# A change to a kernel

A Trainium2 kernel in Tile. Each change is traced through the code before it is run; then its result is given, and at the end why.

## The inputs

From the reference program:

~~~python
kernel_name = 'mk_sandwich_d1_jaxref_r4_343e3b'
_drawn_inputs = setup_inputs
def setup_inputs(seed: int=0):
    np.random.seed(seed)
    _w = jnp.asarray
    def _L0_attn_setup():
        import jax, jax.numpy as jnp
        import numpy as np
        H = 16
        G = 4
        THETA = 10000.0
        def _rope(x, cos, sin):
            x0 = x[..., ::2]
            x1 = x[..., 1::2]
            r0 = x0 * cos - x1 * sin
            r1 = x0 * sin + x1 * cos
            return jnp.stack([r0, r1], axis=-1).reshape(x.shape)
        key = jax.random.key(seed)
        ks = jax.random.split(key, 5)
        B, S, D = (2, 512, 256)
        return {'x': jax.random.normal(ks[0], (B, S, D), jnp.float32), 'Wq': jax.random.normal(ks[1], (D, D), jnp.float32) * 0.02, 'Wk': jax.random.normal(ks[2], (D, D // G), jnp.float32) * 0.02, 'Wv': jax.random.normal(ks[3], (D, D // G), jnp.float32) * 0.02, 'Wo': jax.random.normal(ks[4], (D, D), jnp.float32) * 0.02}
    _L0_attn_in = _L0_attn_setup()
    def _L0_ffn_setup():
        import jax, jax.numpy as jnp
        import numpy as np
        THRESH_FACTOR = 0.7
        def ternary_quantize(w):
            delta = THRESH_FACTOR * jnp.mean(jnp.abs(w))
            return jnp.where(w > delta, 1.0, jnp.where(w < -delta, -1.0, 0.0)).astype(w.dtype)
        key = jax.random.key(seed)
        k1, k2, k3 = jax.random.split(key, 3)
        B, S, D_IN, D_OUT = (8, 1024, 256, 256)
        inp = {'input': jax.random.normal(k1, (B, S, D_IN), dtype=jnp.float32), 'weight': jax.random.normal(k2, (D_OUT, D_IN), dtype=jnp.float32) * (1.0 / np.sqrt(D_IN)), 'alpha': jnp.ones((1,), dtype=jnp.float32), 'bias': jax.random.normal(k3, (D_OUT,), dtype=jnp.float32) * (1.0 / np.sqrt(D_IN))}
        return inp
    _L0_ffn_in = _L0_ffn_setup()
    _d = {'L0_attn_x': _L0_attn_in['x'], 'L0_attn_Wq': _L0_attn_in['Wq'], 'L0_attn_Wk': _L0_attn_in['Wk'], 'L0_attn_Wv': _L0_attn_in['Wv'], 'L0_attn_Wo': _L0_attn_in['Wo'], 'L0_ffn_weight': _L0_ffn_in['weight'], 'L0_ffn_alpha': _L0_ffn_in['alpha'], 'L0_ffn_bias': _L0_ffn_in['bias']}
    _x0 = _d['L0_attn_x']
    _d['L0_attn_x'] = jax.random.normal(jax.random.fold_in(jax.random.key(seed), 1), (8, 1024, 256), dtype=_x0.dtype)
    del _x0
    return _d
def setup_inputs(seed=0):
    import zlib
    import numpy as np
    out = dict(_drawn_inputs(seed))
    spreads = {}
    factors = {'L0_attn_Wq': 3.738, 'L0_attn_Wk': 3.697, 'L0_ffn_bias': 8.0}
    for name, (base, spread) in spreads.items():
        noise = np.random.default_rng([zlib.crc32(name.encode()), seed]).standard_normal(out[name].shape)
        drawn = base * np.exp(spread * noise) if base else spread * noise
        out[name] = jnp.asarray(drawn.astype(out[name].dtype))
    for name, factor in factors.items():
        out[name] = (out[name] * factor).astype(out[name].dtype)
    return out
~~~

## The kernel

This version passes the check below. Parts that the changes do not touch are left out, as marked.

~~~python
from contextlib import ExitStack
import concourse.bass as bass
import concourse.tile as tile
from concourse import mybir
from concourse.masks import make_identity
from concourse._compat import with_exitstack
F32 = mybir.dt.float32
F32R = mybir.dt.float32r
AF = mybir.ActivationFunctionType
ALU = mybir.AluOpType
AX = mybir.AxisListType
PSUM = bass.MemoryType.PSUM
DRAM = bass.MemoryType.DRAM
P = 128
H = 16
HKV = 4
G = H // HKV
HD = 16
UT = 4
UQ = UT * P
# ... lines 21 to 23 left out
def kernel_body(
    ctx: ExitStack,
# ... lines 26 to 41 left out
):
    nc = tc.nc
    B, S, D = x.shape
    DK = HKV * HD
    ROT = D + DK
    QKV = ROT + DK
    ND = D // P
    NK = S // P
    UPB = S // UQ
    NU = B * UPB
# ... lines 52 to 69 stand in the diff
        t = xp.tile([P, UT, D], F32, tag=tag, name=f"{tag}_{u}", bufs=bufs)
        src = x[b, half * UQ : (half + 1) * UQ, :].rearrange("(t p) d -> p t d", p=P)
        for ts in (slice(0, 2), slice(2, 4)) if u == 0 else (slice(0, 4),):
            nc.sync.dma_start(out=t[:, ts, :], in_=src[:, ts, :])
        return t
    x_sb = {0: load_x(0, "x", 2)}
# ... lines 76 to 83 left out
    nc.scalar.copy(ident_r, ident)
    wqkv = tailp.tile([P, ND, QKV], F32, tag="hl0", name="wqkv")
    for src, lo, n in ((w_q, 0, D), (w_k, D, DK), (w_v, ROT, DK)):
# ... lines 87 to 90 left out
    cos_k_sb = const.tile([P, NK, DK // 2], F32, name="cos_k_sb")
    sin_k_sb = const.tile([P, NK, DK], F32, name="sin_k_sb")
    nc.sync.dma_start(out=cos_k_sb, in_=cos_k)
    nc.sync.dma_start(out=sin_k_sb, in_=sin_k)
    fill_d = dram.tile([2, 32 * P], F32, tag="fill", name="fill_d", bufs=1)
    for half in range(UPB):
        tok = slice(half * UQ, (half + 1) * UQ)
        nc.sync.dma_start(out=cos_q_sb[:, tok], in_=cos_q[:, tok])
        nc.sync.dma_start(out=sin_q_sb[:, tok], in_=sin_q[:, tok])
        if half == 0:
            nc.sync.dma_start(out=fill_d.rearrange("i (p c) -> p i c", p=32), in_=fill)
            x_sb[1] = load_x(1, "x", 2)
    cos_kt_sb, sin_kt_sb = (const.tile([P, UPB, P], F32, name=f"{n}_kt_sb") for n in ("cos", "sin"))
    nc.sync.dma_start(out=cos_kt_sb, in_=cos_kt)
    nc.sync.dma_start(out=sin_kt_sb, in_=sin_kt)
    bias_bc = const.tile([P, D], F32, name="bias_bc")
# ... lines 107 to 109 left out
    k_st, v_aug, q_st = [], [], []
    for i in range(2):
        q_st.append(const.tile([P, G, 2, UQ], F32R, name=f"q_st{i}"))
    for i in range(3):
        k_st.append(const.tile([P, 2, S], F32R, name=f"k_st{i}"))
        v_aug.append(const.tile([P, NK, HKV, 32], F32, name=f"v_aug{i}"))
    def fill_rows(st, value, lo, n):
        flat = "p c t -> p (c t)" if len(st.shape) == 3 else "p j c t -> p (j c t)"
        for a in range(2):
            dst = st[64 * a + lo : 64 * a + lo + n].bitcast(F32).rearrange(flat)
            width = dst.shape[1]
            nc.sync.dma_start(
                out=dst, in_=fill_d[value : value + 1, 0:width].to_broadcast([n, width])
            )
    def fill_constant_parts(i):
        if i > 0:
            fill_rows(k_st[i], 1, NROW, 64 - NROW)
        nc.gpsimd.memset(v_aug[i], 1.0)
    def split_hi(eng, hi, src):
        if eng is nc.gpsimd:
            eng.tensor_scalar(hi, src, 1.0, 0.0, ALU.mult, ALU.add)
        else:
            nc.scalar.copy(hi, src)
    def split_lo(eng, lo, src, hi):
        eng.tensor_tensor(lo, src, hi.bitcast(F32), ALU.subtract)
    def split(eng, hi, lo, src, hi_eng=None):
        split_hi(hi_eng or eng, hi, src)
        split_lo(eng, lo, src, hi)
    def parts_of(w, name):
        return [const.tile(list(w.shape), F32R, name=name + l) for l in "hl"]
    def by_pairs(w):
# ... lines 141 to 153 stand in the diff
        ffn["ones"] = work.tile([P, P], F32, tag="qt", name="ones", bufs=1)
        nc.gpsimd.memset(ffn["ones"], 1.0)
        ffn["w"] = tailp.tile([P, ND, D], F32, tag="a0", name="fw")
        nc.sync.dma_start(out=ffn["w"], in_=ffn_w.rearrange("(c p) d -> p c d", p=P))
    def add_up():
        part = ffn["part"] = small.tile([P, 1], F32, tag="part", name="part")
        nc.vector.tensor_reduce(part, ffn["w"], AX.XY, ALU.add, apply_absolute_value=True)
    def threshold():
        tot = psum([P, 1], "tot")
        nc.tensor.matmul(tot, ffn["ones"], ffn["part"], start=True, stop=True)
        delta = ffn["delta"] = small.tile([P, 2], F32, tag="delta", name="delta")
        for i, sign in enumerate((1.0, -1.0)):
            nc.scalar.mul(delta[:, i : i + 1], tot, sign / (D * D))
    def ternarize():
        fw, delta = ffn["w"], ffn["delta"]
        nc.gpsimd.tensor_scalar(delta, delta, THRESH_FACTOR, 0.0, ALU.mult, ALU.add)
        up = ffn["up"] = tailp.tile([P, ND, D], F32, tag="a1", name="up")
        down = tailp.tile([P, ND, D], F32, tag="x10", name="down")
# ... lines 172 to 174 left out
    def transpose_ternary():
        pt = psum([P, ND, D], "pt_w")
        for oc in range(ND):
            for dc in range(ND):
                nc.tensor.transpose(
                    pt[:, dc, oc * P : (oc + 1) * P], ffn["up"][:, oc, dc * P : (dc + 1) * P], ident
                )
        nc.scalar.copy(wt, pt)
    def ln_stats(src):
        n = src.shape[1]
# ... lines 185 to 190 left out
        sc = small.tile([P, 2, 2], F32, tag="lnsc", name="lnsc")[:, :, :n]
        nc.gpsimd.tensor_scalar(sc[:, 1, :], mv[:, :, 1], EPS, 1.0, ALU.add, ALU.mult)
        nc.gpsimd.tensor_tensor(sc[:, 1, :], sc[:, 1, :], mhalf[:, :n], ALU.pow)
        nc.gpsimd.tensor_scalar(sc[:, 0, :], mv[:, :, 0], -1.0, 0.0, ALU.mult, ALU.add)
        return mv, sc
    def ln_apply(eng, dst, src, stats):
        mv, sc = stats
        for t in range(src.shape[1]):
            if eng is nc.scalar:
                eng.activation(dst[:, t, :], src[:, t, :], AF.Identity, bias=sc[:, 0, t : t + 1])
                eng.mul(dst[:, t, :], dst[:, t, :], sc[:, 1, t : t + 1])
                continue
            eng.tensor_scalar(
                dst[:, t, :],
                src[:, t, :],
                sc[:, 0, t : t + 1] if eng is nc.gpsimd else mv[:, t, 0:1],
                sc[:, 1, t : t + 1],
                ALU.add if eng is nc.gpsimd else ALU.subtract,
                ALU.mult,
            )
    def transposed(src, tag, name, copy=nc.scalar.copy):
        pt = psum([P, ND, 2 * P], f"pt_{name}", F32R)
# ... lines 213 to 217 left out
        dst = work.tile([P, ND, 2 * P], F32R, tag=tag, name=name, bufs=2 if tag[0] == "x" else 1)
        copy(dst, pt.bitcast(F32))
        return dst
    TERMS = ((0, 0), (0, 1), (1, 0))
    def chunk(part, c):
        return part[c] if isinstance(part, list) else part[:, c]
    def product(out, left, right, terms=TERMS):
        steps = [(i, j, c) for i, j in terms for c in range(ND)]
        for k, (i, j, c) in enumerate(steps):
            nc.tensor.matmul(
                out,
                chunk(left[i], c),
                chunk(right[j], c),
                start=(k == 0),
                stop=(k == len(steps) - 1),
            )
    def columns(parts, lo, n=P):
        return [part[:, :, lo : lo + n] for part in parts]
# ... lines 236 to 241 left out
    class Project:
        def __init__(self, u, eng):
# ... lines 244 to 252 left out
            else:
                self.xn = [
                    tailp.tile([P, 2, D], F32, tag=f"xn{p}", name=f"xn_{u}_{p}") for p in range(2)
                ]
                self.xs = [
                    [ep.tile([P, 2, D], F32R, tag="e", name=f"xs_{u}_{p}_{l}") for l in range(2)]
                    for p in range(2)
                ]
        def stats(self, p):
            self.sc[p] = ln_stats(x_sb[self.u][:, 2 * p : 2 * p + 2, :])
        def norm(self, p, eng=None):
            src = x_sb[self.u][:, 2 * p : 2 * p + 2, :]
            ln_apply(eng or self.eng, self.xn[p], src, self.sc[p])
# ... lines 266 to 274 left out
        def x(self, p, l):
            self.xt[p, l] = transposed(self.xs[p][l], f"xt{l}", f"xt{l}_{self.u}_{p}")
        def kv(self, p):
            if p == 0:
                self.pkv = psum([P, UQ], f"pkv_{self.u}")
            xt = [self.xt[p, l] for l in range(2)]
            product(self.pkv[:, self.tokens(p)], columns(wqkv_s, D, 2 * DK), xt)
            if p == 1:
                self.kv_t = qkp.tile([P, UQ], F32, tag="kv_t", name=f"kv_t_{self.u}")
                nc.scalar.copy(self.kv_t, self.pkv)
        def v(self):
            lo = 0 if self.u < 2 else DK
            pt = psum([P, UT, P], f"ptv_{self.u}")
            for t in range(UT):
                src = self.kv_t[lo:, t * P : (t + 1) * P]
                nc.tensor.transpose(pt[:, t, lo:], src, ident[lo:, lo:])
            if lo == 0:
                self.k_rot = qkp.tile([P, UT, DK], F32, tag="k_rot", name=f"k_rot_{self.u}")
                nc.scalar.copy(self.k_rot, pt[:, :, :DK])
            if self.u == 0:
                self.split_q(0, (0,))
            nc.scalar.copy(
                v_aug[self.b % 3][:, self.half * UT : (self.half + 1) * UT, :, 0:HD],
                pt[:, :, DK:].rearrange("p t (r d) -> p t r d", d=HD),
            )
        def rotate_k(self):
            eng, ts = self.eng, slice(self.half * UT, (self.half + 1) * UT)
            rot = self.k_rot
            t2 = work.tile([P, UT, DK], F32, tag="t2k", name=f"t2k_{self.u}", bufs=1)
# ... lines 304 to 308 left out
            cos = cos_k_sb[:, ts].unsqueeze(3).to_broadcast([P, UT, DK // 2, 2])
            eng.tensor_tensor(pairs, pairs, cos, ALU.mult)
            eng.tensor_tensor(rot, rot, t2, ALU.add)
        def split_k(self):
            self.k_parts = qkp.tile([P, UT, 2, DK], F32R, tag="k_parts", name=f"ks_{self.u}")
            hi, lo = (self.k_parts[:, :, l] for l in range(2))
            split(self.eng, hi, lo, self.k_rot, nc.scalar)
        def k(self):
            pt = psum([P, UQ], f"ptk_{self.u}", F32R)
            for t in range(UT):
                nc.tensor.transpose(
                    pt[:, t * P : (t + 1) * P],
                    self.k_parts[:, t].rearrange("p l d -> p (l d)"),
                    ident_r,
                )
            self.hl["k"] = ep.tile([P, UQ], F32R, tag="e", name=f"hlk_{self.u}")
# ... lines 325 to 332 stand in the diff
            src = d_k.rearrange("(m e) (g t) -> e g m t", e=2, t=P)
            for e in range(2):
                nc.sync.dma_start(out=self.k_rot[:, e, :], in_=src[e])
        def kt(self):
            rotate(
                self.eng, self.k_rot, cos_kt_sb[:, self.half], sin_kt_sb[:, self.half],
                work.tile([P, 2, P], F32, tag="t2k", name=f"t2k_{self.u}", bufs=1),
            )
            hl = qkp.tile([P, 2, 2, P], F32R, tag="k_parts", name=f"ks_{self.u}")
            split(self.eng, hl[:, 0], hl[:, 1], self.k_rot)
            dk = self.dk = dram.tile([2, DK, UQ], F32, tag="dk", name=f"dk_{self.u}")
            dst = dk.rearrange("l (m e) (g t) -> l e g m t", e=2, t=P)
            for l in range(2):
# ... lines 346 to 358 stand in the diff
            eng = eng or self.eng
            ts = slice(self.half * UQ + 2 * p * P, self.half * UQ + 2 * (p + 1) * P)
            rot = self.q_rot[:, :, self.tokens(p)]
            t2 = work.tile([P, 2, 2 * P], F32, tag="t2", name=f"t2_{self.u}_{p}", bufs=1)
            rotate(eng, rot, cos_q_sb[:, ts], sin_q_sb[:, ts], t2)
        def split_q(self, p, parts=(0, 1), eng=None, hi_eng=None):
            if "q" not in self.hl:
                self.hl["q"] = qkp.tile([P, 2, 2, UQ], F32R, tag="hl", name=f"hlq_{self.u}")
            eng, src = eng or self.eng, self.q_rot[:, :, self.tokens(p)]
            hi, lo = (self.hl["q"][:, l, :, self.tokens(p)] for l in range(2))
            if 0 in parts:
# ... lines 370 to 377 stand in the diff
            dq[self.u] = dram.tile([2, D, UQ], F32, tag="dq", name=f"dq_{self.u}")
            rows = dq[self.u].rearrange("l (b c i e) t -> l c b i (e t)", c=2, e=2, i=HD // 2)
            for l in range(2):
                for c in range(2):
                    src = self.hl["q"][64 * c : 64 * (c + 1), l].rearrange("p e t -> p (e t)")
                    nc.sync.dma_start(out=rows[l, c], in_=src.bitcast(F32))
        def stack_keys(self):
            keys = slice(self.half * UQ, (self.half + 1) * UQ)
            src = self.dk.rearrange("l (r a d) t -> a l d r t", a=2, d=HD)
            for a in range(2):
                for band, l in enumerate((0, 0, 1)):
                    row = 64 * a + HD * band
                    nc.sync.dma_start(
                        out=k_st[self.b % 3][row : row + HD, :, keys].bitcast(F32), in_=src[a, l]
                    )
    def row_pickers():
# ... lines 394 to 398 left out
        half = small.tile([P, P // 2], F32, tag="half", name="half", bufs=1)
        nc.vector.tensor_tensor(half, ident[:, : P // 2], ident[:, P // 2 :], ALU.add)
        eye = half.rearrange("p (a j d) -> p j a d", a=2, j=G)
        for e in range(2):
            for band, l in enumerate((0, 1, 0)):
                rows = sel[:, l, e].rearrange("p j (a b d e) -> p j a b d e", a=2, e=2, d=HD // 2)
                nc.vector.tensor_copy(rows[:, :, :, band, :, e], eye)
        eye = ident.rearrange("p (l r a d) -> p l r a d", l=2, r=2, a=2)
        for band, l in enumerate((0, 0, 1)):
            rows = selk.rearrange("p r (a b d) -> p r a b d", a=2, d=HD)
            nc.vector.tensor_copy(rows[:, :, :, band, :], eye[:, l])
        shift = const.tile([P, 1], F32, name="shift")
        rows = ident.rearrange("p (a d) -> p a d", a=2)[:, :, NROW:]
        nc.vector.tensor_reduce(shift, rows, AX.XY, ALU.add)
        nc.vector.tensor_scalar(shift, shift, -1.0, None, ALU.mult)
        low = const.tile([8 * UT, 1], F32, name="low")
        rows = ident[: 8 * UT, : 8 * UT].rearrange("p (a l x) -> p a l x", a=2, l=2)[:, :, 1]
        nc.vector.tensor_reduce(low, rows, AX.XY, ALU.add)
        nc.vector.tensor_scalar(low, low, -1.0, None, ALU.mult)
        return sel, selk, shift, low
    class PickRows:
        def __init__(self, sels):
            self.sel, self.selk, self.shift = sels[:3]
        def k(self, u, r):
            ps = psum([P, UQ], f"pk_{u}_{r}")
            nc.tensor.matmul(ps, self.selk[:, r], projects[u].hl["k"], start=True, stop=True)
            nc.scalar.activation(
                k_st[0][:, r, u * UQ : (u + 1) * UQ], ps, AF.Identity, bias=self.shift
            )
        def q(self, j, c, p=None):
            tok = slice(0, UQ) if p is None else slice(2 * p * P, 2 * (p + 1) * P)
            ps = psum([P, UQ], f"pqs_{j}_{c}")[:, tok]
            rows = slice(64 * c, 64 * (c + 1))
            for k, (l, e) in enumerate(((0, 0), (0, 1), (1, 0), (1, 1))):
                nc.tensor.matmul(
                    ps,
                    self.sel[rows, l, e, j, :],
                    projects[0].hl["q"][rows, l, e, tok],
                    start=(k == 0),
                    stop=(k == 3),
                )
            copy = nc.vector.tensor_copy if j == p == 0 else nc.scalar.copy
            copy(q_st[0][:, j, c, tok], ps)
# ... lines 442 to 449 left out
        fill_rows(q_st[u % 2], 0, NROW, 64 - NROW if u == 1 else 2)
    mx = {}
    def block_queries(i, r2=slice(None)):
        u, j = divmod(i, G)
        if u < NU - 1:
            return q_st[u % 2][:, j, r2, :]
# ... lines 456 to 495 stand in the diff
        nc.vector.tensor_reduce(m, halves, AX.X, ALU.max)
    def shift_rows(i):
        m = mhl.pop(i)
        pm = psum([8 * UT, P], f"pm_{i}")
        nc.tensor.transpose(pm, m.rearrange("p a l x -> p (a l x)"), ident)
        mh = work.tile([8 * UT, P], F32R, tag="mh", name=f"mh_{i}")
        nc.scalar.copy(mh, pm)
        mhl[i] = pm, mh
    def shift_low(i):
        pm, mh = mhl.pop(i)
        ml = work.tile([8 * UT, P], F32R, tag="ml", name=f"ml_{i}")
        nc.vector.scalar_tensor_tensor(ml, mh.bitcast(F32), sels[3], pm, ALU.mult, ALU.add)
        n = 4 * UT
        for a in range(2):
            row = 64 * a + NROW
            dst = block_queries(i)[row : row + 2].bitcast(F32)
            if len(dst.shape) == 4:
                dst = dst.rearrange("l j c t -> l (j c) t")
            shifts[i] = nc.sync.dma_start(out=dst, in_=ml[n * a : n * a + n, :].bitcast(F32)).ins
    es, av_ps, av_sb, d_av = {}, {}, {}, {}
    def exp_scores(n, r2, a, sc):
        i, kt = divmod(n, NK)
        queries = block_queries(i, r2)
        rows = slice(64 * a, 64 * a + 64)
        nc.tensor.matmul(
            sc if len(queries.shape) == 2 else sc.rearrange("p (j t) -> p j t", j=G),
            k_st[(i // G // UPB) % 3][rows, r2, kt * P : (kt + 1) * P],
            queries[rows],
# ... lines 524 to 538 stand in the diff
        va = v_aug[(i // G // UPB) % 3]
        if first == 0:
            av_ps[0] = ps_av.tile([P, UQ], F32, tag="av", name=f"av_{i}")
        for kt in range(first // UQ, (end - 1) // UQ + 1):
            lo, hi = max(first - kt * UQ, 0), min(end - kt * UQ, UQ)
            for r in (1, 2, 3, 0):
                nc.tensor.matmul(
                    av_ps[0][32 * r : 32 * r + 32, lo:hi],
                    va[:, kt, r, :],
                    es[i * NK + kt, r // 2, r % 2][:, lo:hi],
                    start=(kt == 0 and lo == 0),
                    stop=(kt == NK - 1 and hi == UQ),
                )
    def av_out(i):
        u, j = divmod(i, G)
        a = av_sb[u, j] = avp.tile([P, UQ], F32, tag="avsb", name=f"avsb_{i}")
        if i < NU * G - 1:
            nc.scalar.copy(a, av_ps[0])
        else:
            half = UQ // 2
            nc.scalar.copy(a[:, :half], av_ps[0][:, :half])
            nc.vector.tensor_copy(a[:, half:], av_ps[0][:, half:])
# ... lines 561 to 564 left out
    class Tail:
        width = 2
        def __init__(self, u):
            self.u = u
            self.xr = load_x(u, "xr", 1)
            self.a, self.on, self.hl, self.xt, self.x1, self.sc = {}, {}, {}, {}, {}, {}
        def new(self, what, p):
            shape, dtype = ([P, 2, 2, D], F32R) if what == "hl" else ([P, 2, D], F32)
            return tailp.tile(shape, dtype, tag=f"{what}{p}", name=f"{what}_{self.u}_{p}")
        def eng(self, p):
            return nc.gpsimd
        def copy(self, p):
            return nc.scalar.copy
        def tiles(self, p):
            return slice(self.width * p, self.width * (p + 1))
        def fetch(self):
# ... lines 581 to 587 left out
            self.den = small.tile([P, UQ // 8], F32, tag="den", name=f"den_{self.u}", bufs=1)
# ... lines 589 to 591 left out
        def invert(self):
# ... lines 593 to 603 left out
        def scale(self, c):
            nc.gpsimd.tensor_tensor(self.on[c], self.on[c], self.a[c], ALU.mult)
            self.split(c)
        def heads(self, t):
            tok = slice(t * P, (t + 1) * P)
            return [
                [self.hl[c][:, l].rearrange("p t d -> p (t d)")[:, tok] for c in range(2)]
                for l in range(2)
            ]
        def split(self, p):
            hl = self.hl[p] = self.new("hl", p)
            if self.eng(p) is nc.gpsimd:
                split_hi(nc.gpsimd, hl[:, 0], self.on[p])
            else:
                self.copy(p)(hl[:, 0], self.on[p])
# ... lines 619 to 630 stand in the diff
            self.eng(p).tensor_tensor(x1, x1, self.xr[:, self.tiles(p), :], ALU.add)
        def norm(self, p):
            self.on[p] = self.new("xn", p)
            ln_apply(self.eng(p), self.on[p], self.x1[p], self.sc[p])
        def stats_a(self, p):
            self.sc[p] = ln_stats(self.a[p])
            self.add(p)
        def stats_x(self, p):
            self.sc[p] = ln_stats(self.x1[p])
            self.norm(p)
            self.split(p)
        def stats_f(self, p):
            self.sc[p] = ln_stats(self.a[p])
            self.end(p)
        def ffn(self, p):
            eng = self.eng(p)
            pf = psum([P, self.width, D], f"pf_{self.u}_{p}")
            for t in range(self.width):
                xt = columns([self.xt[p, l] for l in range(2)], t * P)
                product(pf[:, t, :], xt, [wt], ((0, 0), (1, 0)))
            f = self.a[p] = self.new("a", p)
            bias = bias_bc.unsqueeze(1).to_broadcast([P, self.width, D])
            if eng is nc.gpsimd:
                nc.scalar.activation(f, pf, AF.Identity, scale=alpha_bc)
# ... lines 655 to 657 left out
        def end(self, p):
            u, f = self.u, self.a[p]
            ln_apply(self.eng(p), f, f, self.sc[p])
            self.eng(p).tensor_tensor(f, self.x1[p], f, ALU.add)
            b, half = divmod(u, UPB)
            tiles = out[b, half * UQ : (half + 1) * UQ, :].rearrange("(t p) d -> p t d", p=P)
            nc.sync.dma_start(out=tiles[:, self.tiles(p), :], in_=f)
    class LastTail(Tail):
        width = 1
        def __init__(self, u):
            super().__init__(u)
            self.xn = qkp.tile([P, UT, D], F32, tag="xn", name="xn_last", bufs=2)
        def new(self, what, p):
# ... lines 671 to 673 left out
            if what == "hl":
                tile = k_st[i][:, p // 2, (p % 2) * 2 * D : (p % 2 + 1) * 2 * D]
# ... lines 676 to 679 left out
        def copy(self, p):
            return nc.vector.tensor_copy if p == 1 else nc.scalar.copy
        def heads(self, t):
            return [self.xt[t, l] for l in range(2)]
        def n(self, t):
            pt = psum([P, G, HKV, 32], f"po_{self.u}_{t}")
# ... lines 686 to 691 left out
            if self.eng(t) is nc.gpsimd:
                po = work.tile([P, G, HKV, 32], F32, tag="qt", name=f"pos_{self.u}_{t}", bufs=1)
                nc.scalar.copy(po, pt)
                pt = po
            rec = small.tile([P, G, HKV], F32, tag="rec", name=f"rec_{self.u}_{t}")
# ... lines 697 to 705 left out
        def o(self, p):
            xt = transposed(self.hl[p][:, :, 0, :], "ot0", f"ot_{self.u}_{p}", self.copy(p))
            for l in range(2):
                self.xt[p, l] = xt[:, :, l * P : (l + 1) * P]
        x = o
        def sa(self, p):
            self.sc[p] = ln_stats(self.a[p])
        sf = sa
        def sx(self, p):
            self.sc[p] = ln_stats(self.x1[p])
        def warm(self, n):
            for _ in range(n):
                nc.tensor.matmul(self.junk, ident_r, k_st[1][:, 0, :UQ], start=True, stop=True)
    todo = {}
    def at(step, f, *args):
        assert step >= -START
        todo.setdefault(step, []).append((f, args))
# ... lines 723 to 727 left out
    def part(of, u, name, *args):
        getattr(of[u], name)(*args)
    wo_s = []
    def prepare_wo():
        wo = tailp.tile([P, ND, D], F32, tag="xn1", name="wo")
        rows = w_o.rearrange("(r c h d) n -> h r d c n", r=HKV, c=2, h=2)
        for i in range(2 * HKV):
            nc.sync.dma_start(out=wo[HD * i : HD * (i + 1)], in_=rows[i // HKV, i % HKV])
        wo_s.extend(parts_of(wo, "wo"))
        split(nc.gpsimd, *wo_s, wo)
    def load(u):
# ... lines 739 to 745 stand in the diff
        (10, "n", 0), (13, "o", 0), (15, "attn", 0), (16, "stats_a", 0), (19, "stats_x", 0),
        (21, "n", 1), (22, "x", 0), (23, "o", 1), (23, "ffn", 0), (24, "attn", 1),
        (25, "stats_a", 1), (25, "stats_f", 0), (26, "n", 2), (27, "stats_x", 1), (28, "o", 2),
# ... lines 749 to 761 stand in the diff
            nc.tensor.matmul(warm[0], ident_r, sels[0][:, 0, 0], start=True, stop=True)
    x_parts = [("x", p, l) for p in range(2) for l in range(2)]
    def pick(name, *args):
        getattr(picks[0], name)(*args)
    def second(name, *args):
        return lambda: getattr(projects[1], name)(*args)
    def third(name, *args):
        return lambda: getattr(projects[2], name)(*args)
    def behind_shift(i, f, *args):
        with tc.issue_after(shifts[i]):
            f(*args)
    for k, fs in enumerate((
        [second("x", 1, 0), second("x", 1, 1), second("kv", 0)],
        [second("kv", 1), (pick, "q", 0, 0, 1), (pick, "q", 0, 1, 1), second("v"),
         second("rotate_k"), second("split_k")],
        [(pick, "q", 1, 0), (keep_warm, 1)],
        [(keep_warm, 3), second("k"), (keep_warm, 4), (pick, "k", 1, 0), (pick, "k", 1, 1),
         (keep_warm, 2)],
        [(pick, "q", 1, 1), second("q_product", 0), third("stats", 0),
         third("norm", 0, nc.scalar)],
        [second("q_product", 1), third("stats", 1), third("hi", 0, nc.scalar), third("lo", 0),
         (pick, "q", 2, 0)],
        [(pick, "q", 2, 1), third("norm", 1, nc.scalar), third("hi", 1, nc.scalar),
         third("lo", 1), (keep_warm, 3), (fill_constant_parts, 1)],
# ... lines 786 to 792 stand in the diff
        [(fill_constant_parts, 2)],
        [],
        [third("q", 0)],
        [(behind_shift, 1, third("kt"))],
        [third("q", 1), (behind_shift, 1, stack_queries, 1)],
        [third("q_to_dram")],
# ... lines 799 to 801 left out
    def behind_latest(f, *args):
        behind_shift(max(shifts), f, *args)
    for u in range(3, NU):
        start = SPU * (u - 4)
        steps = P_FIRST if u == 3 else [k for k, *_ in P_PARTS]
# ... lines 807 to 813 left out
        first = 25 if u == 4 else steps[0]
        at(start + first, begin_project, u)
        for k, (_, *p) in zip([first + (u == 4), *steps[1:]], P_PARTS):
            behind = [behind_latest] if p[0] in ("kt", "q_to_dram") else []
            at(start + k, *behind, part, projects, u, *p)
    for u in range(2, NU):
        at(SPU * (u - 1) + 1, stack_queries, u)
    for u in range(NU - 1):
        start = SPU * (u + 1)
        at(start + 1, begin_tail, u)
        steps = [k for k, *_ in T_PARTS] if u < NU - 2 else T_LAST
        for k, (_, *p) in zip(steps, T_PARTS):
            at(start + k, part, tails, u, *p)
    at(SPU * (NU - 1) + 8, begin_tail, NU - 1)
    for k, *p in L_PARTS:
        at(SPU * (NU - 1) + k, part, tails, NU - 1, *p)
    def maxima_by(s):
# ... lines 831 to 883 stand in the diff
            if last == 4 * NK:
# ... lines 885 to 910 stand in the diff
    with tc.manual_schedule(engines={E.PE, E.DVE, E.Activation, E.Pool}):
        sels = row_pickers()
        warm.append(ps_av.tile([P, UQ], F32, tag="av", name="warm"))
        keep_warm(11)
        p0 = projects[0] = Project(0, nc.vector)
        p1 = projects[1] = Project(1, nc.gpsimd)
        for p in range(2):
            p0.stats(p)
        wqkv_s = parts_of(wqkv, "wqkv")
        nc.scalar.copy(by_place(wqkv_s[0]), by_pairs(wqkv))
        nc.scalar.copy(wqkv_s[0][:, :, D:], wqkv[:, :, D:])
# ... lines 922 to 926 left out
        split_lo(nc.gpsimd, wqkv_s[1][:, :, D:], wqkv[:, :, D:], wqkv_s[0][:, :, D:])
        split_lo(nc.gpsimd, by_place(wqkv_s[1]), by_pairs(wqkv), by_place(wqkv_s[0]))
# ... lines 929 to 933 left out
        for p in x_parts:
            part(projects, 0, *p)
        p0.q_product(0)
        p0.kv(0)
        p0.kv(1)
        p0.rotate_q(0)
# ... lines 940 to 942 left out
        p1.lo(0)
        p1.norm(1)
        p0.q_product(1)
        p0.rotate_k()
        p0.split_k()
        p0.split_q(0, (1,))
# ... lines 949 to 955 stand in the diff
        picks[0].k(0, 0)
        picks[0].q(0, 1, 0)
        picks[0].k(0, 1)
        p1.x(0, 0)
        p1.x(0, 1)
        p0.split_q(1, eng=nc.gpsimd, hi_eng=nc.scalar)
        for n in range(-START, 0):
            start_step(n)
        s = 0
        while s < 8:
            s = window(s)
    with tc.manual_schedule(engines={E.PE, E.DVE, E.Activation}):
        while s < 4 * NSTEP:
            s = window(s)
# ... lines 970 to 976 stand in the diff
        for name, p in (
            ("stats_x", 2), ("n", 3), ("warm", 5), ("o", 3), ("warm", 4), ("attn", 3), ("x", 2),
            ("warm", 4), ("sa", 3), ("ffn", 2), ("warm", 8), ("add", 3), ("sx", 3), ("sf", 2),
            ("norm", 3), ("split", 3), ("warm", 8), ("x", 3), ("end", 2), ("warm", 4), ("ffn", 3),
            ("stats_f", 3),
        ):
            getattr(last, name)(p)
def _tables(S, D, DK):
    import numpy as np
    inv = np.float32(1.0) / np.float32(10000.0) ** (
        np.arange(0, D, 2, dtype=np.float32) / np.float32(D)
    )
    ang = np.arange(S, dtype=np.float32)[:, None] * inv[None, :]
    c, s = np.cos(ang), np.sin(ang)
    ck, sk = (np.concatenate([t[:, : HD // 2]] * (DK // HD), axis=1) for t in (c, s))
    of_kt = [
        t.reshape(-1, UT, P, DK // 2).transpose(1, 3, 0, 2).reshape(P, -1, P) for t in (ck, sk)
# ... lines 994 to 1008 left out
def kernel(**inputs):
# ... lines 1010 to 1014 left out
    shape = given["L0_attn_x"].shape
    tables = _tables(shape[1], shape[2], given["L0_attn_Wk"].shape[1])
    for name, table in zip(_TABLES, tables):
        given[f"rope_{name}"] = table
    arrays, args = {}, []
    for name, a in given.items():
        arrays[f"in_{name}"] = a
        args.append(
            nc.dram_tensor(
                f"in_{name}", a.shape, mybir.dt.from_np(a.dtype), kind="ExternalInput"
            ).ap()
        )
    args.append(nc.dram_tensor("out_x", shape, F32, kind="ExternalOutput").ap())
    with tile.TileContext(nc, schedule_with_timeline_sim=True) as tc:
        kernel_body(tc, *args)
    r = run_bass_kernel_spmd(nc, [arrays], core_ids=[0])
    return r.results[0]["out_x"]
~~~

## The check

Each version is built for the chip and then run in the instruction-level simulator with its race detector on. The run must end, and the outputs must be finite and agree with the reference within bounds. A version can fail by a data race, a semaphore race, a deadlock, NaN or inf, wrong values, a read of memory that it has not written, or a refusal by the build. The simulator fills memory that was never written with NaN and refuses most reads of bytes that still belong to an earlier tile. Tile gives a tile its slot at its first write; tiles of one tag take their slots in the order in which the code first writes them, while other ready work may be reordered; a deadlock over slots is found when the kernel is built.

## Change 1, to the kernel above

~~~diff
--- before.py
+++ after.py
@@ -52,18 +52,20 @@
     NROW = 3 * HD
     SPU = G * NK
     NSTEP = NU * SPU
+    E_TILES = 13
     LEAD, START = 13, 10
     const = ctx.enter_context(tc.tile_pool(name="const", bufs=1))
     xp = ctx.enter_context(tc.tile_pool(name="xp", bufs=2))
     small = ctx.enter_context(tc.tile_pool(name="small", bufs=4))
     work = ctx.enter_context(tc.tile_pool(name="work", bufs=2))
     qkp = ctx.enter_context(tc.tile_pool(name="qkp", bufs=1))
-    ep = ctx.enter_context(tc.tile_pool(name="ep", bufs=13))
+    ep = ctx.enter_context(tc.tile_pool(name="ep", bufs=E_TILES))
     avp = ctx.enter_context(tc.tile_pool(name="avp", bufs=5))
     tailp = ctx.enter_context(tc.tile_pool(name="tailp", bufs=1))
     dram = ctx.enter_context(tc.tile_pool(name="dram", bufs=3, space=DRAM))
-    ps_mx = ctx.enter_context(tc.tile_pool(name="ps_mx", bufs=3, space=PSUM))
-    ps_e = ctx.enter_context(tc.tile_pool(name="ps_e", bufs=4, space=PSUM))
+    ps_mx = ctx.enter_context(tc.tile_pool(name="ps_mx", bufs=1, space=PSUM))
+    ps_e = ctx.enter_context(tc.tile_pool(name="ps_e", bufs=3, space=PSUM))
+    ps_m = ctx.enter_context(tc.tile_pool(name="ps_m", bufs=1, space=PSUM))
     ps_av = ctx.enter_context(tc.tile_pool(name="ps_av", bufs=1, space=PSUM))
     def load_x(u, tag, bufs):
         b, half = divmod(u, UPB)
@@ -141,13 +143,11 @@
         return w[:, :, :D].rearrange("p c (m e) -> p c e m", e=2)
     def by_place(w):
         return w[:, :, :D].rearrange("p c (e m) -> p c e m", e=2)
-    spare = [1]
+    spare = [[(ps_mx, "s1"), (ps_m, "mm"), *[(ps_e, "se")] * 3], 0]
     def psum(shape, name, dtype=F32):
-        if spare[0]:
-            spare[0] += 1
-            if spare[0] % 7 < 3:
-                return ps_mx.tile(shape, dtype, tag="sm", name=name)
-        return ps_e.tile(shape, dtype, tag="se", name=name)
+        pool, tag = spare[0][spare[1] % len(spare[0])]
+        spare[1] += 1
+        return pool.tile(shape, dtype, tag=tag, name=name)
     wt = const.tile([P, ND, D], F32R, name="wt")
     ffn = {}
     def measure():
@@ -325,8 +325,7 @@
             nc.scalar.copy(self.hl["k"], pt.bitcast(F32))
         def kv_and_dram(self):
             u = self.u
-            for p in range(2):
-                self.kv(p)
+            self.kv(1)
             d_k = dram.tile([DK, UQ], F32, tag="d_k", name=f"d_k_{u}")
             nc.sync.dma_start(out=d_k, in_=self.kv_t[:DK])
             self.k_rot = qkp.tile([P, 2, P], F32, tag="k_rot", name=f"k_rot_{u}")
@@ -346,13 +345,16 @@
                 for e in range(2):
                     nc.sync.dma_start(out=dst[l, e], in_=hl[:, l, e, :].bitcast(F32))
             self.stack_keys()
-        def q_product(self, p):
+        def q_half(self, p, e=0):
+            if e == 0:
+                self.pq = psum([P, 2, 2 * P], f"pq_{self.u}_{p}")
+            product(self.pq[:, e], columns(wqkv_s, e * P), [self.xt[p, l] for l in range(2)])
+        def q_product(self, p, halves=(0, 1)):
             if self.q_rot is None:
                 self.q_rot = qkp.tile([P, 2, UQ], F32, tag="xn", name=f"q_rot_{self.u}", bufs=2)
-            pq = psum([P, 2, 2 * P], f"pq_{self.u}_{p}")
-            for e in range(2):
-                product(pq[:, e], columns(wqkv_s, e * P), [self.xt[p, l] for l in range(2)])
-            nc.scalar.copy(self.q_rot[:, :, self.tokens(p)], pq)
+            for e in halves:
+                self.q_half(p, e)
+            nc.scalar.copy(self.q_rot[:, :, self.tokens(p)], self.pq)
         def tokens(self, p):
             return slice(2 * p * P, 2 * (p + 1) * P)
         def rotate_q(self, p, eng=None):
@@ -370,8 +372,8 @@
                 split_hi(hi_eng or eng, hi, src)
             if 1 in parts:
                 split_lo(eng, lo, src, hi)
-        def q(self, p):
-            self.q_product(p)
+        def q(self, p, halves=(0, 1)):
+            self.q_product(p, halves)
             self.rotate_q(p)
             self.split_q(p)
         def q_to_dram(self):
@@ -456,40 +458,50 @@
         return q_st[u % 2][:, :, r2, j * P : (j + 1) * P]
     def head_and_tile(i, r2, t):
         return r2 * UT + t if i // G < NU - 1 else 2 * t + r2
-    unmeasured, taken, mhl, shifts = [[], []], [0], {}, {}
-    def max_half(a):
-        if taken[0] % (4 * NK) == 0:
+    groups, singles, taken, mhl, shifts = [], [[], []], [0], {}, {}
+    def group_of_maxima():
+        if not groups:
             i = taken[0] // (4 * NK)
             mx[i] = small.tile([P, 2, 2 * UT, 2], F32, tag="mx", name=f"mx_{i}")
             late = range(2) if i == 0 else (None,)
-            order = [
-                (i, t, r2, ch if first is None else first)
-                for first in late for t in range(UT) for r2 in range(2)
-                for ch in (range(2) if first is None else (first,))
-            ]
-            for queue in unmeasured:
-                queue.extend(order)
-        return a if unmeasured[a] else 1 - a
-    def max_scores(a, pool=ps_mx, tag="sm"):
-        i, t, r2, ch = unmeasured[a].pop(0)
+            for half in late:
+                keys = range(2) if half is None else (half,)
+                order = [(i, t, r2, ch) for t in range(UT) for r2 in range(2) for ch in keys]
+                while len(order) >= 3:
+                    groups.extend(((order[0], order[1]), (order[0], order[2])))
+                    del order[:3]
+                groups.extend((None, x) for x in order)
+        return groups[0]
+    def max_scores(item, a, sm):
+        i, t, r2, ch = item
         u = i // G
         queries = block_queries(i, r2)
         queries = queries[:, t * P : (t + 1) * P] if u < NU - 1 else queries[:, t]
         rows = slice(64 * a, 64 * a + 64)
-        sm = pool.tile([P, 512], F32, tag=tag, name=f"sm_{i}_{a}_{t}_{r2}_{ch}")
-        nc.tensor.matmul(
-            sm,
-            queries[rows],
-            k_st[(u // UPB) % 3][rows, r2, ch * 512 : (ch + 1) * 512],
-            start=True,
-            stop=True,
-        )
+        keys = k_st[(u // UPB) % 3][rows, r2, ch * 512 : (ch + 1) * 512]
+        nc.tensor.matmul(sm, queries[rows], keys, start=True, stop=True)
+        taken[0] += 1
+    def max_one(a):
+        item = group_of_maxima()[0]
+        if not (singles[0] or singles[1]):
+            for queue in singles:
+                queue.append(item)
+        a = a if singles[a] else 1 - a
+        i, t, r2, ch = item = singles[a].pop()
+        sm = ps_mx.tile([P, 512], F32, tag="s1", name=f"s1_{a}_{i}_{t}_{r2}_{ch}")
+        max_scores(item, a, sm)
         x = head_and_tile(i, r2, t)
         nc.vector.tensor_reduce(mx[i][:, a, x, ch : ch + 1], sm, AX.X, ALU.max)
-        taken[0] += 1
+    def max_two(a):
+        i, t, r2, ch = item = groups.pop(0)[1]
+        sm = ps_mx.tile([P, 2, 512], F32, tag="s2", name=f"s2_{i}_{t}_{r2}_{ch}")
+        for k in range(2):
+            max_scores(item, (a + k) % 2, sm[:, k])
+        x = head_and_tile(i, r2, t)
+        nc.vector.tensor_reduce(mx[i][:, :: -1 if a else 1, x, ch], sm, AX.X, ALU.max)
         if taken[0] % (4 * NK) == 0:
             shift_join(i)
-            due.append((taken[0] + (4 if i < 3 else 6), i))
+            due.append((taken[0] + (3 if i < 3 else 6), i))
     def shift_join(i):
         m = mhl[i] = small.tile([P, 2, 2, 2 * UT], F32, tag="mc", name=f"mc_{i}")
         halves = mx.pop(i).unsqueeze(2).to_broadcast([P, 2, 2, 2 * UT, 2])
@@ -524,15 +536,18 @@
             start=True,
             stop=True,
         )
-    def exp_half(s):
-        return s % 2
     def exp_one(s, late=False):
         n, (r2, a) = s // 4, divmod(s % 4, 2)
         assert n // NK in shifts
         i, kt = divmod(n, NK)
         e = es[n, r2, a] = ep.tile([P, UQ], F32, tag="e", name=f"e_{i}_{kt}_{r2}_{a}")
-        pool, tag = (ps_mx, "sm") if late and a else (ps_e, "se")
-        sc = pool.tile([P, 512], F32, tag=tag, name=f"se_{i}_{kt}_{r2}_{a}")
+        name = f"se_{i}_{kt}_{r2}_{a}"
+        if not (late and a):
+            sc = ps_e.tile([P, 512], F32, tag="se", name=name)
+        elif r2:
+            sc = ps_mx.tile([P, 2, 512], F32, tag="s2", name=name)[:, 0]
+        else:
+            sc = ps_mx.tile([P, 512], F32, tag="s1", name=name)
         exp_scores(n, r2, a, sc)
         nc.scalar.activation(e, sc, AF.Exp, scale=1.0 / D**0.5)
     def av_piece(i, first, end):
@@ -619,12 +634,15 @@
             split_lo(self.eng(p), hl[:, 1], self.on[p], hl[:, 0])
         def x(self, p, l):
             self.xt[p, l] = transposed(self.hl[p][:, l], f"ot{l}", f"ot{l}_{self.u}_{p}")
-        def attn(self, p):
-            pa = psum([P, self.width, D], f"pa_{self.u}_{p}")
-            for t in range(self.width):
-                product(pa[:, t, :], self.heads(self.width * p + t), wo_s)
+        def attn_half(self, p, t=0):
+            if t == 0:
+                self.pa = psum([P, self.width, D], f"pa_{self.u}_{p}")
+            product(self.pa[:, t, :], self.heads(self.width * p + t), wo_s)
+        def attn(self, p, tiles=None):
+            for t in tiles or range(self.width):
+                self.attn_half(p, t)
             self.a[p] = self.new("a", p)
-            self.copy(p)(self.a[p], pa)
+            self.copy(p)(self.a[p], self.pa)
         def add(self, p):
             x1 = self.x1[p] = self.new("x1", p)
             ln_apply(self.eng(p), x1, self.a[p], self.sc[p])
@@ -739,7 +757,7 @@
         x_sb[u] = load_x(u, "x", 2)
     P_PARTS = (
         (30, "begin", 0), (35, "x", 0, 0), (36, "x", 0, 1), (37, "begin", 1), (43, "x", 1, 0),
-        (45, "x", 1, 1), (49, "kv_and_dram"), (51, "q", 0), (54, "kt"), (53, "v"), (55, "q", 1),
+        (45, "x", 1, 1), (48, "kv", 0), (49, "kv_and_dram"), (50, "q_half", 0), (51, "q", 0, (1,)), (54, "kt"), (53, "v"), (55, "q_half", 1), (55, "q", 1, (1,)),
         (62, "q_to_dram"),
     )
     L_PARTS = (
@@ -749,13 +767,13 @@
         (29, "attn", 2), (29, "x", 1), (30, "stats_a", 2), (30, "ffn", 1), (31, "stats_f", 1),
     )
     T_PARTS = (
-        (2, "fetch"), (7, "invert"), (8, "scale", 0), (9, "scale", 1), (12, "attn", 0),
-        (15, "attn", 1), (15, "stats_a", 0), (17, "stats_a", 1), (19, "stats_x", 0),
+        (3, "fetch"), (7, "invert"), (8, "scale", 0), (9, "scale", 1), (12, "attn_half", 0), (12, "attn", 0, (1,)),
+        (15, "attn_half", 1), (15, "attn", 1, (1,)), (15, "stats_a", 0), (17, "stats_a", 1), (19, "stats_x", 0),
         (23, "stats_x", 1), (24, "x", 0, 0), (25, "x", 0, 1), (26, "ffn", 0), (27, "x", 1, 0),
         (29, "x", 1, 1), (31, "ffn", 1), (31, "stats_f", 0), (33, "stats_f", 1),
     )
-    P_FIRST = (47, 51, 52, 54, 57, 58, 59, 60, 62, 61, 63, 64)
-    T_LAST = (2, 3, 4, 5, 9, 10, 11, 14, 17, 20, 21, 21, 22, 24, 25, 26, 23, 27)
+    P_FIRST = (47, 51, 52, 54, 57, 58, 59, 59, 60, 60, 62, 61, 63, 63, 64)
+    T_LAST = (3, 5, 6, 7, 9, 9, 10, 10, 11, 14, 17, 20, 21, 21, 22, 24, 25, 26, 23, 27)
     warm = []
     def keep_warm(n):
         for _ in range(n):
@@ -786,7 +804,7 @@
         [third("x", 0, 0), (pick, "q", 3, 0), (keep_warm, 3)],
         [third("x", 0, 1), (pick, "q", 3, 1), second("rotate_q", 0), (keep_warm, 2)],
         [third("x", 1, 0), third("x", 1, 1), second("split_q", 0)],
-        [third("kv_and_dram"), second("rotate_q", 1)],
+        [third("kv", 0), third("kv_and_dram"), second("rotate_q", 1)],
         [third("v"), second("split_q", 1), second("q_to_dram")],
         [],
         [],
@@ -831,53 +849,60 @@
         return s + 4 * START + 2 * sum(s >= k for k in (28, 36, 52, 68, 84, 100))
     def banked(f, args):
         return f in (shift_rows, threshold, transpose_ternary) or (
-            f is part and args[2] in ("x", "q", "v", "kv_and_dram", "attn", "ffn", "n", "o")
+            f is part and args[2] in ("x", "kv", "kv_and_dram", "q_half", "q", "v", "attn_half", "attn", "ffn", "n", "o")
         )
     REGULAR = 40
     LAG = 6
-    ready = []
+    GAP, COLUMNS = 100, 21
+    WEIGHT = {"x": 46, "v": 33, "ffn": 112, "n": 50, "o": 46}
+    WEIGHT |= {k: 81 for k in ("kv", "kv_and_dram", "q_half", "q", "attn_half", "attn")}
+    ready, held = [], []
     def at_hand():
         return bool(due) and (due[0][0] <= taken[0] or taken[0] == 4 * NSTEP)
-    def waits_for_bank():
-        return any(banked(*p) for p in ready) or at_hand()
     def window_size(s):
-        left = 4 * NK - s % (4 * NK)
         if taken[0] == 4 * NSTEP:
             return 4 - s % 4
-        size = 3 if s >= REGULAR and waits_for_bank() else 4
-        return left if left < 4 else 3 if left in (5, 6) else size
-    def maxima_of(s, size):
-        return max(0, min(maxima_by(s + size), 4 * NSTEP) - taken[0])
+        return min(3, 4 * NK - s % (4 * NK))
+    def more_maxima(s):
+        if taken[0] == 4 * NSTEP:
+            return False
+        return taken[0] + (3 if group_of_maxima()[0] else 2) <= maxima_by(s) + 1
     def collect(n):
         ready.extend(todo.pop(n, ()))
     def do_parts(banks):
-        if at_hand():
+        if at_hand() and not held:
             ready.insert(0, (shift_rows, (due.pop(0)[1],)))
+        weight = 0
         while ready:
             f, args = ready[0]
             if banked(f, args):
                 if banks == 0:
                     break
                 banks -= 1
+                held.clear()
+                if f is part and args[2] in ("kv", "q_half", "attn_half"):
+                    held.append(f)
+                weight += WEIGHT.get(args[2], 30) if f is part else 25
             ready.pop(0)
             f(*args)
             if f is shift_rows:
                 split_later.append(args[0])
+        return weight
     def take_low():
         while split_later:
             shift_low(split_later.pop(0))
     def start_step(n):
-        for q in range(4):
-            max_scores(max_half((q + 1) % 2), *((ps_e, "se") if q == 3 else ()))
-            if q == 1:
-                take_low()
+        while more_maxima(4 * n + 3):
+            if group_of_maxima()[0]:
+                max_one(1)
+            max_two(0)
+            take_low()
         collect(n)
         do_parts(99)
     done, split_later, av_at = [], [], [0]
     def av_until(end):
         i, first = divmod(av_at[0], 4 * NK)
-        last = end - i * 4 * NK
-        last = 4 * NK if last >= 4 * NK - 2 else last
+        last = min(end - i * 4 * NK, 4 * NK)
         if last > first:
             av_piece(i, first * P, last * P)
             av_at[0] += last - first
@@ -885,26 +910,39 @@
                 done.append(i)
     def window(s):
         late, size = taken[0] == 4 * NSTEP, window_size(s)
+        regular = REGULAR <= s and not late
+        spare[0] = [(ps_m, "mm")] if regular else [(ps_m, "mm"), (ps_e, "se")]
         if done:
             av_out(done.pop())
-        n, half, end = maxima_of(s, size), None, s + size
-        first = s
-        while s < end or n > 0:
-            for _ in range(min(2, end - s)):
-                exp_one(s, late)
-                half = exp_half(s)
-                s += 1
-            if s - first <= 2:
-                take_low()
-            for _ in range(n if s == end else min(2, n)):
-                half = max_half(1 - half)
-                max_scores(half)
-                n -= 1
+        first, end = s, s + size
+        half = [s % 2]
+        def exps(n):
+            for k in range(s, min(s + n, end)):
+                exp_one(k, late)
+                half[0] = k % 2
+            return min(s + n, end)
+        if more_maxima(end):
+            if group_of_maxima()[0]:
+                max_one(1 - half[0])
+                s = exps(size - 1)
+            else:
+                s = exps(1)
+            take_low()
+            max_two(1 - half[0])
+        s = exps(size)
         take_low()
+        while more_maxima(end):
+            if group_of_maxima()[0]:
+                max_one(1 - half[0])
+            max_two(half[0])
         for step in range(first // 4, s // 4):
             collect(step)
-        do_parts(4 - size if REGULAR <= first and not late else 99)
-        av_until(s - (4 if late else LAG))
+        weight = do_parts(1 if regular else 99)
+        if late:
+            av_until(s - 4)
+        else:
+            least = (s + 3 - E_TILES + 3) // 4 * 4
+            av_until(min(s - LAG, max(least, av_at[0] + round((GAP - weight) / COLUMNS))))
         return s
     E = mybir.EngineType
     due, picks = [], []
@@ -949,7 +987,7 @@
         p1.hi(1, nc.scalar)
         p0.rotate_q(1, nc.gpsimd)
         p0.k()
-        spare[0] = 0
+        spare[0] = [(ps_m, "mm"), *[(ps_e, "se")] * 3]
         picks.append(PickRows(sels))
         picks[0].q(0, 0, 0)
         p1.lo(1, nc.vector)
@@ -970,7 +1008,7 @@
         av_until(s)
         av_out(done.pop())
         assert av_at[0] == s and not (todo or due or ready or split_later or done)
-    spare[0] = 1
+    spare[0] = [(ps_mx, "s1"), (ps_m, "mm"), *[(ps_e, "se")] * 3]
     with tc.manual_schedule(engines={E.PE, E.DVE, E.Activation, E.Pool}):
         last = tails[NU - 1]
         last.junk = ps_av.tile([P, UQ], F32, tag="av", name="junk")
~~~

### Trace

1. Hunks in order.
- Pools: `E_TILES = 13` names the old bufs. PSUM pools become ps_mx bufs=1 (tags s1, s2), ps_e bufs=3, ps_m bufs=1, ps_av 1.
- `psum()` walks a list of (pool, tag) pairs.
- `kv_and_dram` runs only `kv(1)`; `q_half` and `attn_half` leave a PSUM tile open between parts.
- Maxima: `max_one` (one bank) and `max_two` (two banks, one reduce, output step -1 when a=1). The due margin goes from 4 to 3.
- `exp_one`: late tiles with a=1 go to s1/s2.
- Tables: P_PARTS, P_FIRST, T_PARTS, T_LAST; one list adds `third("kv", 0)`.
- Scheduler: `held`, weights, `more_maxima`, `start_step`, `window`, `av_until`. `spare[0]` is reset in two places.

2. Banks. s1 holds [P,512] fp32, 2 KiB, one bank. s2 holds [P,2,512], two banks. The sum is 1+2+3+1+1 = 8, the bank count in the Trainium skill's page on PSUM. Every `psum()` shape is at most 512 fp32. It fits exactly.

3. Do the maxima cover each item once? For i≥1, `order` has 16 items: five triples give ten groups `(o0,o1),(o0,o2)`, then `(None, x)`. Each group takes 3, the last takes 2: 32 = 4*NK. In the first group, `singles` gets o0 in both queues and one half pops; the second group finds one queue full and `a if singles[a] else 1 - a` takes the other. For i=0, each late half has 8 items: four groups (12) plus two None (4), twice, 32. The multiple of 32 is always reached in `max_two`, where `shift_join` sits.

4. `max_two(1)`: k=0 puts half 1 in `sm[:, 0]`, k=1 puts half 0 in `sm[:, 1]`; output `:: -1` writes index 1, then 0. The halves match. Shapes: [P,2,512] reduced on X gives [P,2]. The two matmuls use different row tiles, but each writes its own bank, so the row-tile collision rule is met. The output is in SBUF with a negative free-dim step. The Trainium skill's VectorE page lists step ±1 as a mode condition, so negative steps exist; whether the slice syntax accepts one is not printed.

5. Are queries and keys written before the first maxima? START gives limit `4(n+10)+4` in `start_step(n)`: taken 3, 6, 12, 16 for n=-10..-7, then 19 at n=-6. The second key half starts at n=-6, after the list with `(pick, "k", 1, ...)` if list k goes at step k-10 (that line is left out; its alignment agrees with the old counts). Tokens t=2 start at n=-8, after `(pick, "q", 0, c, 1)`. Taken reaches 32 at n=-3.

6. Table lengths: P_PARTS 15, P_FIRST 15; T_PARTS 20, T_LAST 20. `zip` drops nothing. `attn(0, (1,))` computes tile 1 after `attn_half(0)` has done tile 0. LastTail has `tiles=None` and width 1, so `attn_half(p, 0)` allocates.

7. Can a held tile block the single mm slot? In regular windows every `psum()` uses mm. Open spans are kv→kv_and_dram, q_half→q, attn_half→attn. For u≥4 they sit at steps 48/49, 50/51, 55/55; modulo 32 these are 16/17, 18/19, 23/23. Banked tail parts sit at 12, 15, 24–27, 29, 31: none inside. The attn pairs share a step and are appended consecutively. For u=3 the pairs at 27, 28, 31 are adjacent. `ready` is FIFO; the only front insertion is shift_rows, and `at_hand() and not held` stops it. No intruder.

8. Shift rows keep `pm` open until `shift_low`. A regular window has banks=1, so shift_rows uses it and the next banked part breaks out; the next window calls `take_low()` before `do_parts`. Before s=40, `do_parts(99)` allows more. Could mm be asked for again before `shift_low`, with a `max_one` reduce ahead of it on VectorE? That would be a cycle.
- Block 0: due (35, 0), met at n=-2. The ready list after it holds `x` and `pick q`, two `psum()` calls in a rotation of four (mm, se×3): no reuse of pm's slot. `start_step(-1)` reaches `take_low`.
- Block 1: due 67. Window ending 24 takes 64, ending 27 takes 67 (limit 68). `range(6, 6)` collects nothing, so shift_rows is alone. The next window runs `take_low`.
- Block 2: due 99, well past s=40, regular.
- Block 63: `taken == 4*NSTEP` triggers it in a window still regular, near step 499, where T_LAST's pairs (9, 10) are past and nothing is held.
The cycle is not formed.

9. `assert n // NK in shifts`: `shifts[1]` is made in window 27–30, before `exp_one(32)` and before `behind_shift(1, ...)` at step 7. Later blocks finish maxima about 20 before the block begins, due 6 more: about 14 to spare, more than a held delay of one or two windows.

10. e slots. After a window at s, up to three tiles come next; four tiles free only when a kt completes. Required: av_at ≥ the multiple of 4 at or above s-10. `least = (s + 3 - 13 + 3)//4*4 = (s-7)//4*4`, equal to it. At s=30: least 20; the next window reaches 32, 12 live. The upper bound s-6 needs tile (s-7)//4*4+3 ≤ s-4, written. Clipping at 32m: least > 32m needs s ≥ 32m+11, and the previous window at s ≥ 32m+8 already forced av_at ≥ 32m. In the change to late, s%4=0 gives size 4 from s-8: 12 live. All within 13.

11. av accumulation: `start` only at kt=0, lo=0 clears the bits of the bank's quadrant; later columns overwrite on first touch and add afterwards. The single av tile is re-taken only after `av_out(done.pop())` at the next window's start.

12. Tail fetch at step 3: collected when s ≥ 16 in the block. av_at reaches the boundary by s=32m+9 at the latest, and `av_out` follows in the next window, from 9. The data exists before the fetch.

13. Late exps: s1 and s2 are free of maxima; `[:, 0]` of s2 is a whole bank. The last phase's rotation holds five slots and its parts close their tiles themselves.

14. Capacity: 25 banked parts per unit (11 project, 10 tail, 4 shifts) against 44 windows. `kt` for u=3 lands by about step 34; maxima of u=2 start near s=204, step 51. No stale key is read.

15. Weighing: no fault was followed to its end. The riskiest new access is the single mm slot under held tiles and `pm`; it closes by `if at_hand() and not held` together with `do_parts(1 if regular else 99)`. What stays open is the reversed output slice and the unprinted list placement. The forecast is a pass.

Verdict before the run: it passes the check (chance of passing: 77 in 100).

### Result

The version passed the check. It also gave the right result on a Trainium2 chip.

## Why change 1 passed

A near version deadlocked:

~~~text
DeadlockException: Deadlock detected!
Tile x_7_6196 (needed by I-6197, InstDMACopy from kernel.py::75) is waiting for a slot of tag 'x' of pool 'xp' (bufs=2); all of that tag's slots are held by x_5_3300, x_6_4748.
Tile xr_2_5158 (needed by I-5159, InstDMACopy from kernel.py::75) is waiting for a slot of tag 'xr' of pool 'xp' (bufs=1); all of that tag's slots are held by xr_1_3710.
Tile pm_7_3037 (needed by I-3038, InstMatmult from kernel.py::512) is waiting for a slot of tag 'mm' of pool 'ps_m' (bufs=1); all of that tag's slots are held by pq_4_0_2979.
If the tiles on a line above must be live at the same time, raise bufs= for their tag or give some of them another tag.
[cut]
~~~

From that version to this one:

~~~diff
--- before.py
+++ after.py
@@ -857,5 +857,5 @@
     WEIGHT = {"x": 46, "v": 33, "ffn": 112, "n": 50, "o": 46}
     WEIGHT |= {k: 81 for k in ("kv", "kv_and_dram", "q_half", "q", "attn_half", "attn")}
-    ready = []
+    ready, held = [], []
     def at_hand():
         return bool(due) and (due[0][0] <= taken[0] or taken[0] == 4 * NSTEP)
@@ -871,5 +871,5 @@
         ready.extend(todo.pop(n, ()))
     def do_parts(banks):
-        if at_hand():
+        if at_hand() and not held:
             ready.insert(0, (shift_rows, (due.pop(0)[1],)))
         weight = 0
@@ -880,4 +880,7 @@
                     break
                 banks -= 1
+                held.clear()
+                if f is part and args[2] in ("kv", "q_half", "attn_half"):
+                    held.append(f)
                 weight += WEIGHT.get(args[2], 30) if f is part else 25
             ready.pop(0)
@@ -890,5 +893,5 @@
             shift_low(split_later.pop(0))
     def start_step(n):
-        while more_maxima(4 * n + 4):
+        while more_maxima(4 * n + 3):
             if group_of_maxima()[0]:
                 max_one(1)
~~~

The easiest break is the single slot of `ps_m`, tag `mm`. In a regular window every `psum()` takes it, and `q_half` leaves `self.pq` open until the later part `q` writes its second half and copies it out. `do_parts` puts `shift_rows` at the front of `ready`, so it could fall between the two. Its `pm` would then wait for a slot whose release stands behind it in the manually scheduled code order.

The near version did that. The message says that `pm_7_3037` waits for `mm` (bufs=1), held by `pq_4_0_2979`: project 4's `q_half` at step 50 was done and `q` at step 51 was not. The `x` and `xr` lines are likely consequences.

Here `held.append(f)` marks an open tile after `kv`, `q_half` or `attn_half`, and `if at_hand() and not held` keeps the shift out until the next banked part has run `held.clear()`. That part is the partner: from project 4 on, the spans, modulo 32, are 16/17, 18/19 and 23/23, while the tail's banked parts are at 12, 15, 24 to 27, 29 and 31. The fourth hunk, in `start_step`, only lowers the limit of the maxima before the first window; both versions have taken 44 at the end of that window, so it plays no part in this deadlock. In the other direction, `pm` is last read in `shift_low`; one banked part per regular window and `take_low()` in the next window close it. The deciding rule, a slot held until the tile's last use, is in the message and the code's order.

The trace in hindsight. Step 7 decided it, with step 8 for the opposite direction; both name the real guard. Step 9 is false in "Later blocks finish maxima about 20 before the block begins": block 2 reaches 96 in the window ending at 53, 11 before 64, with a margin of 3; block 3 reaches 128 at 79, 17 before 96. The assert still holds: block 2's `shift_rows` comes in that same window, and its `shift_low` in the next. Step 1 is false in "`spare[0]` is reset in two places": it is assigned in `window`, before `PickRows` and before the last tail, three places. Step 5 rested on the left-out placement of the lists. The result settles that the reversed output slice builds and runs.

To carry over. When a change leaves a tile of a one-slot tag open between two scheduled parts, check every path that can put another user of that tag between them, front insertions into the ready list above all.
